# A change to a kernel

A Trainium2 kernel in raw Bass. Each change is traced through the code before it is run; then its result is given, and at the end why.

## The inputs

From the reference program:

~~~python
kernel_name = 'mk_conv_preact_d4_conv_nhwc256_r2_0079f7'
~~~

The reference program's inputs, by name, type and shape:

~~~text
x: float32 [4, 96, 96, 128]
L0_conv_W_qkv: float32 [128, 384]
L0_conv_b_qkv: float32 [384]
L0_conv_W_proj: float32 [128, 128]
L0_conv_b_proj: float32 [128]
L1_conv_w: float32 [3, 3, 4, 128]
L1_conv_b: float32 [128]
L1_conv_gamma: float32 [128]
L1_conv_beta: float32 [128]
L2_conv_w1: float32 [1, 1, 128, 32]
L2_conv_b1: float32 [1, 1, 1, 32]
L2_conv_w2: float32 [3, 3, 128, 32]
L2_conv_b2: float32 [1, 1, 1, 32]
L2_conv_w3: float32 [1, 1, 128, 1]
L2_conv_b3: float32 [1, 1, 1, 1]
L3_conv_w1: float32 [1, 1, 128, 32]
L3_conv_b1: float32 [1, 1, 1, 32]
L3_conv_w2: float32 [3, 3, 128, 32]
L3_conv_b2: float32 [1, 1, 1, 32]
L3_conv_w3: float32 [1, 1, 128, 1]
L3_conv_b3: float32 [1, 1, 1, 1]
~~~

## The kernel

This version passes the check below. Parts that the changes do not touch are left out, as marked.

~~~python
from contextlib import ExitStack
import numpy as np
import concourse.bass as bass
from concourse import mybir
F32 = mybir.dt.float32
F32R = mybir.dt.float32r
ALU = mybir.AluOpType
ACT = mybir.ActivationFunctionType
AX = mybir.AxisListType
P = 128
SIDE = 96
IMG = SIDE * SIDE
BANK = 512
HEADS, HD, WIN = 8, 16, 64
QUAD = 4 * WIN
# ... lines 16 to 19 left out
TR = 4
TILE = TR * SIDE
TILES = IMG // TILE
PITCH = SIDE + 2
# ... lines 24 to 31 left out
    rows, own = np.arange(OUT_P), np.arange(2 * P - CB)
# ... lines 33 to 50 left out
def wait(eng, sem, n):
    if not isinstance(n, int) or n > 0:
        eng.wait_ge(sem, n)
class Chain:
    def __init__(self, eng, sem):
        self.eng, self.sem, self.n = eng, sem, 0
# ... lines 57 to 60 left out
class Shared:
# ... lines 62 to 70 left out
        self.bank = [self.psum[:, i, :] for i in range(8)]
    def sb(self, ctx, name, shape, dt=F32):
        return ctx.enter_context(self.nc.sbuf_tensor(name, shape, dt))
    def sem(self, name):
        self.sems.append(self.nc.alloc_semaphore(name=name))
        return self.sems[-1]
# ... lines 77 to 82 left out
def split_product(nc, out, w_hi, w_lo, x_hi, x_lo, start=True, stop=True):
    nc.tensor.matmul(out, w_hi, x_hi, start=start, stop=False)
    nc.tensor.matmul(out, w_hi, x_lo, start=False, stop=False)
    return nc.tensor.matmul(out, w_lo, x_hi, start=False, stop=stop)
def as_f32(ap):
    return ap.bitcast(F32)
# ... lines 89 to 100 left out
        block = ctx.enter_context(nc.Block())
        @block.sync
        def _(sp):
            sp.dma_start(sh.const[:, :], const_dram).then_inc(const_in, 16)
            with sp.Fori(0, rounds) as g:
                for i in range(LOAD_RING):
                    sp.wait_ge(turned, g * CHUNKS + 2 * i + 2)
                    sp.dma_start(raw[:, i], x_v[:, i, :, bass.ds(g, 1), :].rearrange("p t g c -> p (t g) c"))\
                        .then_inc(raw_in[i], 16)
# ... lines 110 to 125 left out
        def _(act):
            act.sem_inc(kept, CHUNKS)
            with act.Fori(0, rounds) as g:
                for n in range(CHUNKS):
                    chunk = g * CHUNKS + n
                    act.wait_ge(turned, chunk + 1 + CHUNKS)
                    nc.scalar.activation(sh.x[:, bass.ds(chunk * BANK, BANK)], sh.bank[n][:, :],
                                         ACT.Copy).then_inc(kept, 1)
        @block.vector
        def _(dve):
            with dve.Fori(0, rounds) as g:
                for n in range(CHUNKS):
                    chunk = g * CHUNKS + n
                    dve.wait_ge(kept, chunk + 1 + CHUNKS)
                    nc.vector.bn_stats(sh.stats[:, bass.ds(chunk * 6, 6)],
                                       sh.x[:, bass.ds(chunk * BANK, BANK)]).then_inc(counted, 1)
# ... lines 142 to 149 left out
def group_norm_stage(sh, tag, chunks, centre_only=False):
# ... lines 151 to 154 left out
        chain, asked, rooted = sh.sem(f"{tag}_chain"), sh.sem(f"{tag}_asked"), sh.sem(f"{tag}_rooted")
# ... lines 156 to 158 left out
        block = ctx.enter_context(nc.Block())
        @block.tensor
        def _(pe):
            pe.wait_ge(to_average, 1)
            nc.tensor.matmul(mean_ps, gavg, t3[:, :], start=True, stop=True).then_inc(averaged, 1)
            pe.wait_ge(to_average, 2)
            nc.tensor.matmul(var_ps, gavg, t2[:, :], start=True, stop=True).then_inc(averaged, 1)
        @block.scalar
        def _(act):
            act.wait_ge(asked, 1)
            nc.scalar.activation(t2[:, :], t1[:, :], ACT.Sqrt).then_inc(rooted, 1)
# ... lines 170 to 195 left out
        self.first = b == r == 0
# ... lines 197 to 205 left out
def attention_stage(sh, w_dram, b_dram, tables_dram, x_rows):
    nc, B = sh.nc, sh.images
    with ExitStack() as ctx:
# ... lines 209 to 212 left out
        bias = sh.sb(ctx, "at_bias", [P, 6])
# ... lines 214 to 225 left out
        top = [sh.sb(ctx, f"at_top{p}", [P, HEADS]) for p in range(2)]
# ... lines 227 to 247 left out
        block = ctx.enter_context(nc.Block())
# ... lines 249 to 254 left out
            def spread(q, i):
                sp.wait_ge(s["k_r"], q + 1)
                if not is_prologue(q):
                    sp.wait_ge(s["scores"], q - 1)
                for h in range(HEADS):
                    sp.dma_start(k_bd[i][HD * h:HD * (h + 1), h % (HEADS // 2), :],
                                 k_r[i][HD * h:HD * (h + 1), :]).then_inc(kbd_in[i], 16)
# ... lines 262 to 400 left out
        def _(dve):
# ... lines 402 to 407 left out
            dve.sem_inc(s["shifted"], 2)
# ... lines 409 to 418 left out
            def step(n, j, row):
                i = j % 2
                dve.wait_ge(s["scores"], n + 1)
                for p in range(2):
                    src = ps_s[:, :, QUAD * p:QUAD * (p + 1)].rearrange("p b (h m) -> p b h m", m=WIN)
                    out = prob[i][p][:, :, :].rearrange("p (b h) m -> p b h m", b=2)
                    split = [P, 2, HEADS // 2, WIN]
                    dve.wait_ge(s["turned"], n * 2 + p + 1)
                    if row.masked:
                        table = tables[:, T_LIM:T_LIM + WIN].unsqueeze(1).unsqueeze(1).broadcast_to(split)
                        nc.vector.tensor_tensor(out, src, table, ALU.min).then_inc(s["limited"], 1)
                        src = out
# ... lines 431 to 462 left out
        def _(pe):
# ... lines 464 to 470 left out
            def project_in(q, i):
# ... lines 472 to 475 left out
                for m in (2, 3, 0, 1):
                    out = (ps_q, ps_k)[m // 2][:, m % 2 * QUAD:(m % 2 + 1) * QUAD]
                    cols = slice(m * P, (m + 1) * P)
# ... lines 479 to 556 left out
FIT = 6
SPAN = FIT + 2
CB = 16
BLOCKS_C = P // CB
GROUPS = SIDE // FIT
HALF = GROUPS // 2
ROW_AT = (0, 1, 7, 2, 3, 4, 5, 6)
OUT_P = FIT * CB
# ... lines 565 to 567 left out
def row_copy(sh, x_rows, b, n):
    image = sh.x[:, b * IMG:(b + 1) * IMG].rearrange("p (r c) -> p r c", c=SIDE)
    r = ROW_AT[n] if n < SPAN else (0, SPAN - 1)[n - SPAN]
    g0, g1 = (1 if r == 0 else 0), (GROUPS - 1 if r == SPAN - 1 else GROUPS)
    top = FIT * g0 - 1 + r
    if n >= SPAN:
        g0, g1, top = (0, 1, 0) if r == 0 else (GROUPS - 1, GROUPS, SIDE - 1)
    return (x_rows[b, ROW_AT.index(r), :, g0:g1, :], image[:, top:top + FIT * (g1 - g0 - 1) + 1:FIT, :])
def conv1_stage(sh, w_dram, b_dram, x_rows, y_dram):
# ... lines 577 to 580 left out
    with ExitStack() as ctx:
        w_hi = sh.sb(ctx, "c1_w_hi", [P, BLOCKS_C, 3, OUT_P], F32R)
        w_lo = sh.sb(ctx, "c1_w_lo", [P, BLOCKS_C, 3, OUT_P], F32R)
        bias = sh.sb(ctx, "c1_bias", [OUT_P, BLOCKS_C])
# ... lines 585 to 593 left out
        s = {n: sh.sem(f"c1_{n}") for n in (
            "w_in", "b_in", "gathered", "w_hi", "w_lo", "chain", "picked", "spread", "tables", "zeroed", "padded", "hi", "lo",
            "conv", "y_kept", "counted")}
        x_in, y_out = ([sh.sem(f"c1_{n}{i}") for i in range(2)] for n in ("x_in", "y_out"))
# ... lines 598 to 602 left out
        block = ctx.enter_context(nc.Block())
        @block.sync
        def _(sp):
            sp.dma_start(w, w_dram).then_inc(s["w_in"], 16)
            sp.dma_start(bias[:, :], b_dram).then_inc(s["b_in"], 16)
            def load(u):
                if u >= units:
                    return
                b, cb = where(u)
                if u >= 2:
                    sp.wait_ge(s["lo"], 2 * (u - 1))
                if u == (B - 1) * BLOCKS_C:
                    sp.wait_ge(s["gathered"], 16 * ROW_COPIES)
# ... lines 616 to 628 stand in the diff
                             y[0:OUT_P, u % 2, :, :].rearrange("p g x -> p (g x)")).then_inc(y_out[u % 2], 16)
            for i in range(2):
                sp.wait_ge(y_out[i], 16 * (units // 2))
        @block.gpsimd
        def _(pool):
            nc.gpsimd.memset(as_f32(ring_hi[:, :, :, :]), 0.0)
            nc.gpsimd.memset(as_f32(ring_lo[:, :, :, :]), 0.0).then_inc(s["zeroed"], 1)
            pool.wait_ge(s["zeroed"], 1)
            pool.wait_ge(s["tables"], 1)
            for u in range(units):
                pool.wait_ge(x_in[u % 2], 16 * (u // 2 + 1))
                for n, (r, g) in enumerate(((0, 0), (SPAN - 1, GROUPS - 1))):
                    part = slice(CB * ROW_AT.index(r), CB * (ROW_AT.index(r) + 1))
                    wait(pool, s["padded"], 2 * u + n)
# ... lines 643 to 645 left out
        def _(act):
            act.wait_ge(s["w_in"], 16)
            for cb in range(BLOCKS_C):
                nc.scalar.activation(w_hi[:, cb], w[:, cb], ACT.Copy).then_inc(s["w_hi"], 1)
# ... lines 650 to 652 left out
            def hi(h):
# ... lines 654 to 660 left out
                nc.scalar.activation(ring_hi[:, h % C1_RING, :, 1:1 + SIDE],
                                     raw[:, u % 2, h % 2 * HALF:(h % 2 + 1) * HALF, :], ACT.Identity,
                                     bias=minus[:, column(u)]).then_inc(s["hi"], 1)
            def keep_y(t):
# ... lines 665 to 672 left out
                nc.scalar.activation(y[0:OUT_P, u % 2, g:g + 4, :],
                                     sh.bank[t % C1_BANKS][0:OUT_P, 0:TILE].rearrange("p (g c) -> p g c", c=SIDE),
                                     ACT.Identity, scale=scale[0:OUT_P, column(u)],
                                     bias=bias[:, cb:cb + 1]).then_inc(s["y_kept"], 1)
# ... lines 677 to 683 left out
        def _(dve):
# ... lines 685 to 696 left out
            def lo(h):
# ... lines 698 to 720 left out
        def _(pe):
# ... lines 722 to 743 left out
def batch_norm_stage(sh, gb_dram, y_dram, x_dram):
# ... lines 745 to 750 left out
    with ExitStack() as ctx:
# ... lines 752 to 762 left out
        block = ctx.enter_context(nc.Block())
# ... lines 764 to 773 left out
        def _(sp):
            sp.dma_start(gb[:, :], gb_dram).then_inc(s["gb_in"], 16)
            def load(m):
                if m < halves:
                    g = m % 2 * APPLY_G
                    sp.dma_start(y[:, m % 3], y_dram[m // 2, :, :, g:g + APPLY_G, :]).then_inc(y_in[m % 3], 16)
# ... lines 780 to 788 left out
        def _(pe):
            pe.wait_ge(s["chain"], BLOCKS_C + 1)
            nc.tensor.matmul(mean_ps, sh.const[0:OUT_P, C_SAME:C_SAME + OUT_P], mean[:, :], start=True,
                             stop=True).then_inc(s["averaged"], 1)
            pe.wait_ge(s["chain"], BLOCKS_C + 5)
            for cb in range(BLOCKS_C):
                at = C_OWN + P - CB - CB * cb
                last = nc.tensor.matmul(total_ps, sh.const[0:OUT_P, at:at + P], both[:, cb, :],
                                        start=cb == 0, stop=cb == BLOCKS_C - 1)
            last.then_inc(s["averaged"], 1)
        @block.gpsimd
        def _(pool):
            for n in range(chunks):
                if by_pool(n):
                    pool.wait_ge(s["relu"], n + 1)
                    nc.gpsimd.tensor_tensor(rows_of(n), rows_of(n), y[:, n // FIT % 3, n % FIT, :, :], ALU.add)\
                        .then_inc(s["by_pool"], 1)
        @block.scalar
        def _(act):
            act.wait_ge(s["asked"], 1)
            nc.scalar.activation(t2[:, :], t1[:, :], ACT.Sqrt).then_inc(s["rooted"], 1)
            act.wait_ge(s["ready"], 1)
            for n in range(chunks):
                m = n // FIT
                act.wait_ge(y_in[m % 3], 16 * (m // 3 + 1))
                yt = y[:, m % 3, n % FIT, :, :]
                nc.scalar.activation(yt, yt, ACT.Relu, scale=scale[:, 0:1], bias=shift[:, 0:1]).then_inc(s["relu"], 1)
        @block.vector
        def _(dve):
# ... lines 818 to 835 left out
            nc.vector.tensor_tensor(shift[:, :], gb[:, 1:2], t1[:, :], ALU.subtract).then_inc(s["ready"], 1)
            for n in range(chunks):
                if not by_pool(n):
                    dve.wait_ge(s["relu"], n + 1)
                    nc.vector.tensor_tensor(rows_of(n), rows_of(n), y[:, n // FIT % 3, n % FIT, :, :], ALU.add)\
                        .then_inc(s["by_dve"], 1)
                if n % FIT == FIT - 1:
                    m = n // FIT
                    added(dve, m)
# ... lines 845 to 852 stand in the diff
IMG_STRIPS = TILES // STRIP_T
# ... lines 854 to 868 stand in the diff
    nc = sh.nc
    strips = sh.images * IMG_STRIPS
    tiles = strips * STRIP_T
    with ExitStack() as ctx:
        def sb(name, shape, dt=F32):
# ... lines 874 to 911 stand in the diff
                nc.tensor.transpose(sh.bank[0][0:32, 0:P], w[:, W_1:W_1 + 32],
                                    sh.const[:, C_ID:C_ID + P]).then_inc(s["pe_chain"], 1)
# ... lines 914 to 923 stand in the diff
                nc.tensor.matmul(bias_ps, m1[:, :], sh.gshift[:, 0:sh.images], start=True,
                                 stop=True).then_inc(s["pe_chain"], 1)
            @block.vector
            def _(dve):
# ... lines 928 to 942 stand in the diff
                    link(nc.vector.tensor_scalar(m1_f[:, b, :], m1[:, :], sh.gscale[:, b:b + 1], None, ALU.mult))
                link(nc.vector.tensor_copy(m1_hi[:, :, :], m1_f[:, :, :]))
                link(nc.vector.tensor_tensor(m1_lo[:, :, :], m1_f[:, :, :], as_f32(m1_hi[:, :, :]), ALU.subtract))
                dve.wait_ge(s["pe_chain"], 6)
                link(nc.vector.tensor_scalar(bias1[:, :], bias_ps, c1[:, 0:1], None, ALU.add))
# ... lines 948 to 957 left out
                link(nc.vector.tensor_tensor_scan(d2[:, :], d0[:, :], d1[:, :], w[:, W_B3:W_B3 + 1],
                                                  ALU.mult, ALU.add))
                link(nc.vector.tensor_tensor(d2[:, :], d2[:, :], sh.const[:, C_ID:C_ID + P], ALU.mult))
                link(nc.vector.reduce_sum(c3[:, :], d2[:, :], AX.X))
                link(nc.vector.tensor_scalar(scale1[:, :], sh.gscale[:, 0:sh.images], 1.0, None, ALU.add))
# ... lines 963 to 987 stand in the diff
        result = sh.stats[:, 0:TILE]
        inner = slice(1, 1 + SIDE)
        def grid(ap):
            return ap.rearrange("p (g c) -> p g c", c=SIDE)
        def acc(k):
            return ps_z[k % Z_BANKS][:, 0:TILE]
        def first(k):
            return k % IMG_STRIPS == 0
        def final(k):
            return k % IMG_STRIPS == IMG_STRIPS - 1
        def image(k):
            return slice(k // IMG_STRIPS, k // IMG_STRIPS + 1)
# ... lines 1000 to 1020 stand in the diff
            return 0 <= t < tiles
        steps = range(-2, strips + 6)
        block = ctx.enter_context(nc.Block())
        @block.sync
        def _(sp):
            def load(k):
# ... lines 1027 to 1032 stand in the diff
                    sp.wait_ge(relu[q], k + 1)
                    if k >= ROWS_RING:
                        sp.wait_ge(s["f"], STRIP_T * (k - ROWS_RING + 1))
# ... lines 1036 to 1049 stand in the diff
                        sp.wait_ge(s["updated"], STRIP_T * (k + 1))
                        sp.dma_start(x_dram[:, k * STRIP:(k + 1) * STRIP], x[:, k % X_RING, :])\
# ... lines 1052 to 1058 left out
            load(1)
            for k in steps:
                turn(k - 5, 3)
                if k >= 0:
# ... lines 1063 to 1077 stand in the diff
                    pool.wait_ge(s["x_hi"], t + 1)
                    wait(pool, s["s1"], t - 1)
                    nc.gpsimd.tensor_tensor(x_lo[t % 2][:, :], x_tile(t), as_f32(x_hi[t % 2][:, :]),
                                            ALU.subtract).then_inc(s["x_lo"], 1)
                    pool.wait_ge(s["x_lo"], t + 1)
# ... lines 1083 to 1113 stand in the diff
                    if t % STRIP_T == 0:
                        act.wait_ge(x_in[k % 3], 16 * (k // 3 + 1))
                    wait(act, s["s1"], t - 1)
                    wait(act, s["x_lo"], t - 1)
                    nc.scalar.activation(x_hi[t % 2][:, :], x_tile(t), ACT.Copy).then_inc(s["x_hi"], 1)
            def keep_a(t):
                if not has_tile(t):
# ... lines 1121 to 1140 stand in the diff
                        done = k - R_RING[q]
# ... lines 1142 to 1195 stand in the diff
                dve.wait_ge(s["f"], u + 1)
                dve.wait_ge(s["x_scaled"], u + 1)
                if out_dram is None:
                    xt = x_tile(u)
                    nc.vector.tensor_tensor(xt, xt, ps_f, ALU.add).then_inc(s["updated"], 1)
                    dve.wait_ge(s["updated"], u + 1)
                    nc.vector.bn_stats(sh.stats[:, u * 6:(u + 1) * 6], xt).then_inc(s["counted"], 1)
                else:
                    wait(dve, s["out_turned"], u)
                    nc.vector.tensor_tensor(result, x_tile(u), ps_f, ALU.add).then_inc(s["updated"], 1)
            def keep_out(u):
# ... lines 1207 to 1288 stand in the diff
                if out_dram is not None and has_tile(u):
                    pe.wait_ge(s["updated"], u + 1)
                    wait(pe, s["out_kept"], u)
                    for q in range(TILE // P):
# ... lines 1293 to 1295 left out
                t = at + TILE_LEAD
# ... lines 1297 to 1303 stand in the diff
                u = at - TURN_LAG
                if has_tile(u):
                    k, i = u // STRIP_T, u % STRIP_T * TR
# ... lines 1307 to 1309 left out
                    wait(pe, s["updated"], u)
                    nc.tensor.matmul(grid(ps_f), m3[:, :], rows[:, k % ROWS_RING, i:i + TR, :], start=True,
                                     stop=True).then_inc(s["f"], 1)
# ... lines 1313 to 1322 stand in the diff
                fold(k - 4, 2)
                mix(at + 3)
def program(nc, x, const, at_w, at_b, at_tables, c1_w, c1_b, bn, w2, w3, out):
    images = x.shape[0] // IMG
    with ExitStack() as ctx:
        sh = Shared(nc, ctx, images)
        y = nc.dram_tensor("y", [images, P, FIT, GROUPS, SIDE], F32, kind="Internal").ap()
        x_rows = nc.dram_tensor("x_rows", [images, SPAN, P, GROUPS, SIDE], F32, kind="Internal").ap()
# ... lines 1331 to 1346 left out
def row_taps(w):
    w = np.asarray(w).reshape(3, 3, 4, BLOCKS_C, CB // 4, 4)
    out = np.zeros((SPAN, CB // 4, 4, BLOCKS_C, 3, FIT, CB // 4, 4), np.float32)
    for at, r in enumerate(ROW_AT):
        for i in range(FIT):
            if 0 <= r - i <= 2:
# ... lines 1353 to 1374 stand in the diff
    out[:, W_1:W_1B] = w1
    out[:32, W_1B:W_B1] = w1.reshape(4, 32, 32).transpose(1, 0, 2).reshape(32, P)
    out[:32, W_B1] = b1.reshape(32)
    out[:, W_B2] = np.tile(b2.reshape(32), 4)
# ... lines 1379 to 1385 stand in the diff
    from concourse.bass_utils import run_bass_kernel_spmd
    x = np.asarray(inputs["x"])
    images = x.shape[0]
    wq, bq = np.asarray(inputs["L0_conv_W_qkv"]), np.asarray(inputs["L0_conv_b_qkv"])
# ... lines 1390 to 1396 left out
    arrays = {
# ... lines 1398 to 1403 left out
        "c1_b": np.tile(np.asarray(inputs["L1_conv_b"]).reshape(BLOCKS_C, CB).T, (FIT, 1)),
# ... lines 1405 to 1410 left out
    args = [nc.dram_tensor(k, v.shape, F32, kind="ExternalInput").ap() for k, v in arrays.items()]
    args.append(nc.dram_tensor("out", arrays["in_x"].shape, F32, kind="ExternalOutput").ap())
# ... lines 1413 to 1415 left out
~~~

## The check

Each version is built for the chip and then run in the instruction-level simulator with its race detector on. The run must end, and the outputs must be finite and agree with the reference within bounds. A version can fail by a data race, a semaphore race, a deadlock, NaN or inf, wrong values, a read of memory that it has not written, or a refusal by the build. The simulator fills memory that was never written with NaN and refuses most reads of bytes that still belong to an earlier tile.

## Change 1, to the kernel above

~~~diff
--- before.py
+++ after.py
@@ -616,13 +616,13 @@
                 sp.dma_start(raw[:, u % 2, :, :].rearrange("p g c -> p (g c)"),
                              x_rows[b, :, CB * cb:CB * (cb + 1)].rearrange("r c g x -> r c (g x)"))\
                     .then_inc(x_in[u % 2], 16)
-            load(0)
-            load(1)
+            for u in range(3):
+                load(u)
             for u in range(units):
+                load(u + 3)
                 if u < ROW_COPIES:
                     to, source = row_copy(sh, x_rows, B - 1, u)
                     sp.dma_start(to, source).then_inc(s["gathered"], 16)
-                load(u + 2)
                 b, cb = where(u)
                 sp.wait_ge(s["y_kept"], 4 * (u + 1))
                 sp.dma_start(y_dram[b, CB * cb:CB * (cb + 1)].rearrange("c i g x -> i c (g x)"),
@@ -845,8 +845,8 @@
                     for t in range(m * per_half, (m + 1) * per_half):
                         nc.vector.bn_stats(sh.stats[:, t * 6:(t + 1) * 6],
                                            sh.x[:, t * TILE:(t + 1) * TILE]).then_inc(s["counted"], 1)
-W_1, W_1B, W_B1, W_B2, W_3R, W_3C, W_B3, W_E, W_D, W_H, W_END = (
-    0, 32, 160, 161, 162, 290, 291, 292, 1156, 2308, 3460)
+W_1, W_1B, W_B1, W_B2, W_3R, W_3C, W_B3, W_SMALL = 0, 32, 160, 161, 162, 290, 291, 292
+W_E, W_D, W_END = W_SMALL, W_SMALL + 9 * 32, W_SMALL + 9 * 32 + 9 * P
 STRIP_T = 4
 STRIP = STRIP_T * TILE
 STRIP_ROWS = STRIP_T * TR
@@ -854,15 +854,14 @@
 BLOCKS = 4
 Z_BANKS = 5
 X_RING = 9
-A_RING = 2
-A_F = 8
+A_RING = 3
+GROUP_RING = 3 * STRIP_T
 OLD_RING = (2, 3, 4)
 R_RING = (5, 3, 3, 2)
 ROWS_RING = 2
 TURN_LAG = 22
 TILE_LEAD = 5
-STENCIL = [(i, dx) for i in (0, 1, 2, 3, -1, 4) for dx in range(3)]
-PARTS = (STENCIL[:4], STENCIL[4:11], STENCIL[11:])
+TAPS = [(dy, dx) for dy in (0, -1, 1) for dx in range(3)]
 def block_rows(i):
     return slice(32 * i, 32 * (i + 1))
 def stack_stage(sh, tag, w_dram, x_dram, out_dram=None):
@@ -874,38 +873,35 @@
             return sh.sb(ctx, f"{tag}_{name}", shape, dt)
         m1_hi, m1_lo = sb("m1_hi", [P, sh.images, P], F32R), sb("m1_lo", [P, sh.images, P], F32R)
         m3 = sb("m3", [P, P])
-        e_hi, e_lo = sb("e_hi", [P, 3, 9 * 32], F32R), sb("e_lo", [P, 3, 9 * 32], F32R)
-        d_hi, d_lo = sb("d_hi", [P, 3, 3, P], F32R), sb("d_lo", [P, 3, 3, P], F32R)
-        h_hi, h_lo = sb("h_hi", [P, 3, 3, P], F32R), sb("h_lo", [P, 3, 3, P], F32R)
+        taps = sb("taps", [P, W_END - W_SMALL])
+        e = taps[:, 0:W_D - W_E].rearrange("p (y x m) -> p y x m", y=3, x=3)
+        d = taps[:, W_D - W_E:W_END - W_E].rearrange("p (i x m) -> p i x m", i=3, x=3)
         b2, bias1, scale1, shift3 = sb("b2", [P, 1]), *(sb(n, [P, sh.images]) for n in ("bias1", "scale1", "shift3"))
         zero = sb("zero", [P, SIDE])
         s = {n: sh.sem(f"{tag}_{n}") for n in (
-            "w_in", "chain", "pe_chain", "split", "z_zeroed", "a_zeroed", "x_hi", "x_lo", "s1", "a_hi", "a_lo",
+            "w_in", "taps_in", "chain", "pe_chain", "grids_zeroed", "a_zeroed", "x_hi", "x_lo", "s1", "a",
             "top", "bottom", "z", "f", "x_scaled", "updated", "counted")}
-        conv, delta_f, delta_hi, delta_lo, next_hi, next_lo, prev_hi, prev_lo = (
+        conv, delta, lower, upper, shifted, old_kept = (
             [sh.sem(f"{tag}_{n}{i}") for i in range(3)] for n in (
-                "conv", "delta_f", "delta_hi", "delta_lo", "next_hi", "next_lo", "prev_hi", "prev_lo"))
+                "conv", "delta", "lower", "upper", "shifted", "old_kept"))
         relu = [sh.sem(f"{tag}_relu{q}") for q in range(BLOCKS)]
         x_in = [sh.sem(f"{tag}_x_in{i}") for i in range(3)]
         x_out = [sh.sem(f"{tag}_x_out{i}") for i in range(2)]
-        old_in = [[sh.sem(f"{tag}_old{q}_in{i}") for i in range(2)] for q in range(3)]
         rows_in = [[sh.sem(f"{tag}_rows{q}_in{i}") for i in range(2)] for q in range(BLOCKS)]
         if out_dram is not None:
             s.update({n: sh.sem(f"{tag}_{n}") for n in ("out_turned", "out_kept")})
         with ExitStack() as prep:
-            w = sh.sb(prep, f"{tag}_w", [P, W_END])
-            d = sh.sb(prep, f"{tag}_d", [32, 4, P + 1])
+            w = sh.sb(prep, f"{tag}_w", [P, W_SMALL])
+            dm = sh.sb(prep, f"{tag}_dm", [32, 4, P + 1])
             d0, d1, d2, m1 = (sh.sb(prep, f"{tag}_d{i}", [P, P]) for i in range(4))
             m1_f = sh.sb(prep, f"{tag}_m1_f", [P, sh.images, P])
             c1, c3 = sh.sb(prep, f"{tag}_c1", [P, 1]), sh.sb(prep, f"{tag}_c3", [P, 1])
             bias_ps = sh.bank[5][:, 0:sh.images]
-            weights = [(hi, lo, w[:, at:at + n].rearrange("p (i t m) -> p i t m", i=3, t=3))
-                       for hi, lo, at, n in ((d_hi, d_lo, W_D, 9 * P), (h_hi, h_lo, W_H, 9 * P))]
-            weights.append((e_hi, e_lo, w[:, W_E:W_E + 27 * 32].rearrange("p (t m) -> p t m", t=3)))
             block = prep.enter_context(nc.Block())
             @block.sync
             def _(sp):
-                sp.dma_start(w[:, :], w_dram).then_inc(s["w_in"], 16)
+                sp.dma_start(w[:, :], w_dram[:, 0:W_SMALL]).then_inc(s["w_in"], 16)
+                sp.dma_start(taps[:, :], w_dram[:, W_SMALL:W_END]).then_inc(s["taps_in"], 16)
             @block.tensor
             def _(pe):
                 pe.wait_ge(s["w_in"], 16)
@@ -914,10 +910,10 @@
                 for i in range(3):
                     pe.wait_ge(s["chain"], 2 + 2 * i)
                     nc.tensor.matmul(sh.bank[1 + i][0:32, 0:P + 1], w[0:32, W_1B + 32 * i:W_1B + 32 * (i + 1)],
-                                     d[:, i, :], start=True, stop=True).then_inc(s["pe_chain"], 1)
+                                     dm[:, i, :], start=True, stop=True).then_inc(s["pe_chain"], 1)
                 pe.wait_ge(s["chain"], 8)
                 for i in range(4):
-                    last = nc.tensor.transpose(sh.bank[4][:, 32 * i:32 * (i + 1)], d[:, i, 0:P],
+                    last = nc.tensor.transpose(sh.bank[4][:, 32 * i:32 * (i + 1)], dm[:, i, 0:P],
                                                sh.const[0:32, C_ID:C_ID + 32])
                 last.then_inc(s["pe_chain"], 1)
                 pe.wait_ge(s["chain"], 13)
@@ -928,15 +924,15 @@
                 link = Chain(dve, s["chain"])
                 dve.wait_ge(s["w_in"], 16)
                 dve.wait_ge(s["pe_chain"], 1)
-                link(nc.vector.tensor_copy(d[:, 0, 0:P], sh.bank[0][0:32, 0:P]))
-                link(nc.vector.tensor_copy(d[:, 0, P:P + 1], w[0:32, W_B1:W_B1 + 1]))
+                link(nc.vector.tensor_copy(dm[:, 0, 0:P], sh.bank[0][0:32, 0:P]))
+                link(nc.vector.tensor_copy(dm[:, 0, P:P + 1], w[0:32, W_B1:W_B1 + 1]))
                 for i in range(3):
                     dve.wait_ge(s["pe_chain"], 2 + i)
-                    link(nc.vector.tensor_tensor(d[:, i + 1, :], d[:, i, :], sh.bank[1 + i][0:32, 0:P + 1], ALU.add))
+                    link(nc.vector.tensor_tensor(dm[:, i + 1, :], dm[:, i, :], sh.bank[1 + i][0:32, 0:P + 1], ALU.add))
                     own = slice(32 * i, 32 * (i + 1))
-                    link(nc.vector.tensor_tensor(d[:, i + 1, own], d[:, i + 1, own], d[:, 0, own], ALU.subtract))
+                    link(nc.vector.tensor_tensor(dm[:, i + 1, own], dm[:, i + 1, own], dm[:, 0, own], ALU.subtract))
                 for i in range(4):
-                    link(nc.vector.tensor_copy(c1[32 * i:32 * (i + 1), :], d[:, i, P:P + 1]))
+                    link(nc.vector.tensor_copy(c1[32 * i:32 * (i + 1), :], dm[:, i, P:P + 1]))
                 dve.wait_ge(s["pe_chain"], 5)
                 link(nc.vector.tensor_copy(m1[:, :], sh.bank[4][:, 0:P]))
                 for b in range(sh.images):
@@ -963,25 +959,11 @@
                 link(nc.vector.tensor_scalar(shift3[:, :], sh.gshift[:, 0:sh.images], c3[:, 0:1], None, ALU.add))
                 link(nc.vector.tensor_copy(b2[:, :], w[:, W_B2:W_B2 + 1]))
                 link(nc.vector.memset(zero[:, :], 0.0))
-                dve.wait_ge(s["split"], 1)
-                for hi, lo, src in weights:
-                    link(nc.vector.tensor_tensor(lo[:], src, as_f32(hi[:]), ALU.subtract))
-                for i in (1, 2):
-                    link(nc.vector.memset(as_f32(h_lo[block_rows(i), :, :, :]), 0.0))
-            @block.scalar
-            def _(act):
-                act.wait_ge(s["w_in"], 16)
-                for hi, lo, src in weights:
-                    last = nc.scalar.activation(hi[:], src, ACT.Copy)
-                last.then_inc(s["split"], 1)
         x = sb("x", [P, X_RING, STRIP])
         x_hi, x_lo = ([sb(f"x_{n}{i}", [P, TILE], F32R) for i in range(2)] for n in ("hi", "lo"))
-        a_f = sb("a_f", [P, A_F // STRIP_T, STRIP_ROWS, SIDE])
-        a_hi, a_lo = (sb(f"ring_a_{n}", [P, A_RING, STRIP_ROWS + 2, PITCH], F32R) for n in ("hi", "lo"))
+        a = sb("a", [P, A_RING, STRIP_ROWS + 2, PITCH])
         old = [sb(f"old{q}", [P, OLD_RING[q], TILE]) for q in range(3)]
-        delta = sb("delta", [P, 2, TILE])
-        z_hi, z_lo = ([sb(f"ring_z{i}_{n}", [P, 2 * STRIP_T, PITCH], F32R) for i in range(3)] for n in ("hi", "lo"))
-        edge = [sb(f"edge{i}", [P, 2, STRIP_T, PITCH], F32R) for i in range(3)]
+        above, below = ([sb(f"{n}{i}", [P, GROUP_RING, PITCH]) for i in range(3)] for n in ("above", "below"))
         r = [sb(f"r{q}", [P, R_RING[q], TILE]) for q in range(BLOCKS)]
         rows = sb("rows", [P, ROWS_RING, STRIP_ROWS, SIDE])
         ps_z, ps_a, ps_f, ps_out = sh.bank[0:Z_BANKS], sh.bank[5][:, 0:TILE], sh.bank[6][:, 0:TILE], sh.bank[7][:, 0:TILE]
@@ -1000,21 +982,16 @@
         def x_tile(t):
             return x[:, t // STRIP_T % X_RING, t % STRIP_T * TILE:(t % STRIP_T + 1) * TILE]
         def groups(k):
-            return STRIP_T * (k % 2), STRIP_T * (k % 2) + STRIP_T
-        def neighbours(k):
-            lo, hi = groups(k)
-            up = [] if first(k) else [((k - 1) % 2, slice(0, STRIP_T - 1), slice(groups(k - 1)[0] + 1, groups(k - 1)[1])),
-                                      ((k - 1) % 2, slice(STRIP_T - 1, STRIP_T), slice(lo, lo + 1))]
-            if not first(k) and k % 2:
-                up = [((k - 1) % 2, slice(0, STRIP_T), slice(1, STRIP_T + 1))]
-            if final(k):
-                up += [(k % 2, slice(0, STRIP_T - 1), slice(lo + 1, hi)), (k % 2, slice(STRIP_T - 1, STRIP_T), None)]
-            if k % 2:
-                down = [(1, slice(0, STRIP_T), slice(lo - 1, hi - 1))]
-            else:
-                before = None if first(k) else slice(2 * STRIP_T - 1, 2 * STRIP_T)
-                down = [(0, slice(1, STRIP_T), slice(lo, hi - 1)), (0, slice(0, 1), before)]
-            return up, down
+            base = STRIP_T * k % GROUP_RING
+            return slice(base, base + STRIP_T)
+        def pieces(g0, g1, by):
+            out = []
+            while g0 < g1:
+                n = min(g1 - g0, GROUP_RING - g0 % GROUP_RING, GROUP_RING - (g0 + by) % GROUP_RING)
+                at, to = g0 % GROUP_RING, (g0 + by) % GROUP_RING
+                out.append((slice(to, to + n), slice(at, at + n)))
+                g0 += n
+            return out
         def has(k):
             return 0 <= k < strips
         def has_tile(t):
@@ -1027,6 +1004,7 @@
                 if has(k):
                     if k >= X_RING:
                         sp.wait_ge(x_out[(k - X_RING) % 2], 16 * ((k - X_RING) // 2 + 1))
+                    wait(sp, s["x_hi"], STRIP_T * (k - 3) + 1)
                     sp.dma_start(x[:, k % X_RING, :], x_dram[:, k * STRIP:(k + 1) * STRIP]).then_inc(x_in[k % 3], 16)
             def turn(k, q):
                 if has(k):
@@ -1036,14 +1014,6 @@
                     for i in range(BLOCKS):
                         sp.dma_start(rows[block_rows(q), k % ROWS_RING, i::TR, :],
                                      grid(r[q][block_rows(i), k % R_RING[q], :])).then_inc(rows_in[q][k % 2], 16)
-            def keep_old(k, q):
-                if has(k):
-                    sp.wait_ge(s["a_hi"], STRIP_T * (k + 1))
-                    if k >= OLD_RING[q]:
-                        sp.wait_ge(delta_f[q], k - OLD_RING[q] + 1)
-                    for i in range(BLOCKS):
-                        sp.dma_start(grid(old[q][block_rows(i), k % OLD_RING[q], :]),
-                                     a_f[block_rows(q), k % 2, i::TR, :]).then_inc(old_in[q][k % 2], 16)
             def store(k):
                 if has(k):
                     if out_dram is None:
@@ -1063,15 +1033,12 @@
                     load(k + 2)
                 for q in (1, 0, 2):
                     turn(k - 4, q)
-                for q in range(3):
-                    keep_old(k + 1, q)
                 store(k - 6)
             for i in range(2):
                 sp.wait_ge(x_out[i], 16 * ((strips + 1 - i) // 2))
         @block.gpsimd
         def _(pool):
-            nc.gpsimd.memset(as_f32(a_hi[:]), 0.0)
-            nc.gpsimd.memset(as_f32(a_lo[:]), 0.0).then_inc(s["a_zeroed"], 1)
+            nc.gpsimd.memset(a[:], 0.0).then_inc(s["a_zeroed"], 1)
             pool.wait_ge(s["a_zeroed"], 1)
             def low_x(t):
                 if has_tile(t):
@@ -1083,31 +1050,27 @@
                     at = image(t // STRIP_T)
                     nc.gpsimd.tensor_scalar(x_tile(t), x_tile(t), scale1[:, at], shift3[:, at], ALU.mult,
                                             ALU.add).then_inc(s["x_scaled"], 1)
-            def halo(k, row, src, edge_of_image, signal):
-                wait(pool, s["z"], k - 1)
-                for ring in (a_hi, a_lo):
-                    out = ring[:, k % A_RING, row, :]
-                    if edge_of_image:
-                        last = nc.gpsimd.memset(as_f32(out), 0.0)
-                    else:
-                        last = nc.gpsimd.tensor_copy(out, as_f32(ring[:, (k + 1) % A_RING, src, :]))
-                last.then_inc(s[signal], 1)
+            def halo(k, row, of, src, edge_of_image, signal):
+                wait(pool, s["z"], k - A_RING + 1)
+                out = a[:, k % A_RING, row, :]
+                if edge_of_image:
+                    nc.gpsimd.memset(out, 0.0).then_inc(s[signal], 1)
+                else:
+                    nc.gpsimd.tensor_copy(out, a[:, of % A_RING, src, :]).then_inc(s[signal], 1)
             for k in steps:
                 for p in range(STRIP_T):
                     if p == 0 and has(k):
                         if not final(k):
-                            pool.wait_ge(s["a_hi"], STRIP_T * (k + 1) + 1)
-                            pool.wait_ge(s["a_lo"], STRIP_T * (k + 1) + 1)
-                        halo(k, STRIP_ROWS + 1, 1, final(k), "bottom")
+                            pool.wait_ge(s["a"], STRIP_T * (k + 1) + 1)
+                        halo(k, STRIP_ROWS + 1, k + 1, 1, final(k), "bottom")
                     low_x(STRIP_T * k + p + TILE_LEAD + 1)
                     if p == 3 and has(k + 2):
-                        pool.wait_ge(s["a_hi"], STRIP_T * (k + 2))
-                        pool.wait_ge(s["a_lo"], STRIP_T * (k + 2))
-                        halo(k + 2, 0, STRIP_ROWS, first(k + 2), "top")
+                        pool.wait_ge(s["a"], STRIP_T * (k + 2))
+                        halo(k + 2, 0, k + 1, STRIP_ROWS, first(k + 2), "top")
         @block.scalar
         def _(act):
             act.wait_ge(s["a_zeroed"], 1)
-            act.wait_ge(s["z_zeroed"], 1)
+            act.wait_ge(s["grids_zeroed"], 1)
             def high_x(t):
                 if has_tile(t):
                     k = t // STRIP_T
@@ -1121,20 +1084,16 @@
                     return
                 k, at = t // STRIP_T, t % STRIP_T * TR
                 act.wait_ge(s["s1"], t + 1)
-                if t % STRIP_T == 0 and k >= 2:
-                    act.wait_ge(s["z"], k - 1)
-                    act.wait_ge(s["top"], k)
-                    for q in range(3):
-                        act.wait_ge(old_in[q][k % 2], 64 * (k // 2))
-                wait(act, s["a_lo"], t - A_F + 1)
-                bias = bias1[:, image(k)]
-                nc.scalar.activation(a_f[:, k % 2, at:at + TR, :], grid(ps_a), ACT.Relu, bias=bias)
-                nc.scalar.activation(a_hi[:, k % A_RING, 1 + at:1 + at + TR, inner], grid(ps_a), ACT.Relu,
-                                     bias=bias).then_inc(s["a_hi"], 1)
+                if t % STRIP_T == 0 and k >= A_RING:
+                    act.wait_ge(s["z"], k - A_RING + 1)
+                    act.wait_ge(s["top"], k - A_RING + 2)
+                    act.wait_ge(old_kept[2], k - A_RING + 1)
+                nc.scalar.activation(a[:, k % A_RING, 1 + at:1 + at + TR, inner], grid(ps_a), ACT.Relu,
+                                     bias=bias1[:, image(k)]).then_inc(s["a"], 1)
             def keep_r(k, q):
                 if has(k):
                     if q < 3:
-                        act.wait_ge(delta_f[q], k + 1)
+                        act.wait_ge(delta[q], k + 1)
                     else:
                         act.wait_ge(conv[2], k + 1)
                     if k >= R_RING[q]:
@@ -1142,54 +1101,45 @@
                         act.wait_ge(rows_in[q][done % 2], 64 * (done // 2 + 1))
                     nc.scalar.activation(r[q][:, k % R_RING[q], :], acc(k), ACT.Relu,
                                          bias=b2[:, 0:1]).then_inc(relu[q], 1)
-            def high_delta(k, i, e):
+            def spread(k, i):
                 if not has(k):
                     return
-                act.wait_ge(delta_f[i], k + 1)
+                act.wait_ge(delta[i], k + 1)
                 wait(act, conv[i], k - 1)
-                wait(act, prev_hi[i], k)
-                lo, hi = groups(k)
-                nc.scalar.activation(z_hi[i][:, lo:hi, inner], grid(delta[:, e % 2, :]), ACT.Copy)\
-                    .then_inc(delta_hi[i], 1)
-                act.wait_ge(delta_hi[i], k + 1)
-                up, down = neighbours(k)
-                for to, rows_, signal in ((up, block_rows(0), next_hi[i]), (down, block_rows(3), prev_hi[i])):
-                    for n, (slot, at, src) in enumerate(to):
-                        from_ = zero[rows_, :].unsqueeze(1) if src is None else as_f32(z_hi[i][rows_, src, inner])
-                        last = nc.scalar.activation(edge[i][rows_, slot, at, inner], from_, ACT.Copy)
-                        if at.stop == STRIP_T and to is up or to is down and n == len(to) - 1:
-                            last.then_inc(signal, 1)
+                nc.scalar.activation(above[i][0:96, groups(k), inner], below[i][0:96, groups(k), inner], ACT.Copy)\
+                    .then_inc(lower[i], 1)
+                to_next = pieces(STRIP_T * k, STRIP_T * (k + 1) - int(final(k)), 1)
+                for to, at in to_next:
+                    last = nc.scalar.activation(above[i][96:128, to, inner], below[i][96:128, at, inner], ACT.Copy)
+                if final(k):
+                    to = STRIP_T * (k + 1) % GROUP_RING
+                    last = nc.scalar.activation(above[i][96:128, to, inner], zero[96:128, :], ACT.Copy)
+                last.then_inc(upper[i], 1)
             for k in steps:
-                for p in range(STRIP_T):
-                    at = STRIP_T * k + p
-                    if p == 1:
-                        high_delta(k - 2, 1, 3 * k)
-                        keep_r(k - 2, 1)
-                    if p == 2:
-                        high_delta(k - 3, 2, 3 * k + 1)
-                        keep_r(k - 3, 2)
-                    if p == 3:
-                        high_delta(k, 0, 3 * k + 2)
-                        keep_r(k, 0)
-                        keep_r(k - 4, 3)
-                    keep_a(at + TILE_LEAD)
-                    high_x(at + TILE_LEAD + 1)
+                at = STRIP_T * k
+                spread(k - 2, 1)
+                keep_a(at + TILE_LEAD)
+                high_x(at + TILE_LEAD + 1)
+                keep_r(k - 2, 1)
+                keep_a(at + TILE_LEAD + 1)
+                high_x(at + TILE_LEAD + 2)
+                spread(k - 3, 2)
+                keep_a(at + TILE_LEAD + 2)
+                high_x(at + TILE_LEAD + 3)
+                keep_r(k - 3, 2)
+                spread(k, 0)
+                keep_r(k, 0)
+                keep_r(k - 4, 3)
+                keep_a(at + TILE_LEAD + 3)
+                high_x(at + TILE_LEAD + 4)
         @block.vector
         def _(dve):
             for i in range(3):
-                nc.vector.memset(as_f32(z_hi[i][:]), 0.0)
-                nc.vector.memset(as_f32(z_lo[i][:]), 0.0)
-                last = nc.vector.memset(as_f32(edge[i][:]), 0.0)
-            last.then_inc(s["z_zeroed"], 1)
-            dve.wait_ge(s["z_zeroed"], 1)
+                nc.vector.memset(above[i][:], 0.0)
+                last = nc.vector.memset(below[i][:], 0.0)
+            last.then_inc(s["grids_zeroed"], 1)
+            dve.wait_ge(s["grids_zeroed"], 1)
             dve.wait_ge(s["a_zeroed"], 1)
-            def low_a(t):
-                if has_tile(t):
-                    k, at = t // STRIP_T, t % STRIP_T * TR
-                    dve.wait_ge(s["a_hi"], t + 1)
-                    to = (slice(None), k % A_RING, slice(1 + at, 1 + at + TR), inner)
-                    nc.vector.tensor_tensor(a_lo[to], a_f[:, k % 2, at:at + TR, :], as_f32(a_hi[:])[to],
-                                            ALU.subtract).then_inc(s["a_lo"], 1)
             def update(u):
                 if not has_tile(u):
                     return
@@ -1207,82 +1157,92 @@
                 if out_dram is not None and has_tile(u):
                     dve.wait_ge(s["out_turned"], u + 1)
                     nc.vector.tensor_copy(x_tile(u), ps_out).then_inc(s["out_kept"], 1)
-            def low_delta(k, i, e):
+            def keep_old(k, q, parts):
+                if not has(k):
+                    return
+                dve.wait_ge(s["a"], STRIP_T * (k + 1))
+                wait(dve, delta[q], k - OLD_RING[q] + 1)
+                for i in parts:
+                    last = nc.vector.tensor_copy(grid(old[q][block_rows(i), k % OLD_RING[q], :]),
+                                                 a[block_rows(q), k % A_RING, 1 + i:1 + i + 3 * TR + 1:TR, inner])
+                if parts[-1] == BLOCKS - 1:
+                    last.then_inc(old_kept[q], 1)
+            def find_delta(k, i):
                 if not has(k):
                     return
                 if i:
                     dve.wait_ge(conv[i - 1], k + 1)
                 else:
                     dve.wait_ge(s["z"], k + 1)
-                dve.wait_ge(old_in[i][k % 2], 64 * (k // 2 + 1))
-                nc.vector.scalar_tensor_tensor(delta[:, e % 2, :], acc(k), b2[:, 0:1], old[i][:, k % OLD_RING[i], :],
-                                               ALU.add, ALU.subtract).then_inc(delta_f[i], 1)
-                lo, hi = groups(k)
-                wait(dve, prev_lo[i], k)
-                dve.wait_ge(delta_hi[i], k + 1)
-                dve.wait_ge(delta_f[i], k + 1)
-                nc.vector.tensor_tensor(z_lo[i][:, lo:hi, inner], grid(delta[:, e % 2, :]),
-                                        as_f32(z_hi[i][:, lo:hi, inner]), ALU.subtract).then_inc(delta_lo[i], 1)
-                dve.wait_ge(delta_lo[i], k + 1)
-                up, down = neighbours(k)
-                for to, of, into, signal in ((up, 0, 1, next_lo[i]), (down, 3, 2, prev_lo[i])):
-                    for n, (slot, at, src) in enumerate(to):
-                        from_ = zero[block_rows(of), :].unsqueeze(1) if src is None else \
-                            as_f32(z_lo[i][block_rows(of), src, inner])
-                        last = nc.vector.tensor_copy(edge[i][block_rows(into), slot, at, inner], from_)
-                        if at.stop == STRIP_T and to is up or to is down and n == len(to) - 1:
-                            last.then_inc(signal, 1)
+                wait(dve, conv[i], k - 2)
+                dve.wait_ge(old_kept[i], k + 1)
+                nc.vector.scalar_tensor_tensor(below[i][:, groups(k), inner], grid(acc(k)), b2[:, 0:1],
+                                               grid(old[i][:, k % OLD_RING[i], :]), ALU.add, ALU.subtract)\
+                    .then_inc(delta[i], 1)
+            def shift_below(k, i):
+                if not has(k):
+                    return
+                dve.wait_ge(lower[i], k + 1)
+                for to, at in pieces(STRIP_T * k + int(first(k)), STRIP_T * (k + 1), -1):
+                    last = nc.vector.tensor_copy(below[i][0:32, to, inner], above[i][0:32, at, inner])
+                if final(k):
+                    last = nc.vector.tensor_copy(below[i][0:32, groups(k).stop - 1, inner], zero[0:32, :])
+                last.then_inc(shifted[i], 1)
             for k in steps:
-                for p in range(STRIP_T):
-                    at = STRIP_T * k + p
-                    if p == 1:
-                        low_delta(k - 2, 1, 3 * k)
-                    if p == 2:
-                        low_delta(k - 3, 2, 3 * k + 1)
-                    if p == 3:
-                        low_delta(k, 0, 3 * k + 2)
-                    low_a(at + TILE_LEAD)
-                    update(at - TURN_LAG)
-                    keep_out(at - TURN_LAG - 1)
+                at = STRIP_T * k - TURN_LAG
+                find_delta(k - 2, 1)
+                keep_old(k, 0, (0, 1))
+                shift_below(k - 2, 1)
+                keep_old(k, 0, (2, 3))
+                update(at)
+                keep_out(at - 1)
+                keep_old(k, 1, (0, 1))
+                update(at + 1)
+                keep_out(at)
+                find_delta(k - 3, 2)
+                keep_old(k, 1, (2, 3))
+                shift_below(k - 3, 2)
+                update(at + 2)
+                keep_out(at + 1)
+                keep_old(k, 2, (0, 1))
+                find_delta(k, 0)
+                keep_old(k, 2, (2, 3))
+                shift_below(k, 0)
+                update(at + 3)
+                keep_out(at + 2)
         @block.tensor
         def _(pe):
+            pe.wait_ge(s["taps_in"], 16)
             def dense(k, part):
                 if not has(k):
                     return
                 if part == 0:
-                    pe.wait_ge(s["a_lo"], STRIP_T * (k + 1))
-                    pe.wait_ge(s["top"], k + 1)
+                    pe.wait_ge(s["a"], STRIP_T * (k + 1))
                     if k >= Z_BANKS:
                         pe.wait_ge(relu[3], k - Z_BANKS + 1)
+                if part == 1:
+                    pe.wait_ge(s["top"], k + 1)
                 if part == 2:
                     pe.wait_ge(s["bottom"], k + 1)
-                for i, dx in PARTS[part]:
-                    lhs = slice(32 * (4 - i), 32 * (4 - i) + P)
-                    at = (slice(None), k % A_RING, slice(1 + i, 1 + i + 3 * TR + 1, TR), slice(dx, dx + SIDE))
-                    last = split_product(nc, grid(acc(k)), e_hi[:, dx, lhs], e_lo[:, dx, lhs], a_hi[at], a_lo[at],
-                                         start=(i, dx) == STENCIL[0], stop=(i, dx) == STENCIL[-1])
+                for dy, dx in TAPS[3 * part:3 * part + 3]:
+                    for c in range(BLOCKS):
+                        rows_ = slice(1 + c + dy, 1 + c + dy + 3 * TR + 1, TR)
+                        last = nc.tensor.matmul(grid(acc(k)[block_rows(c), :]), e[:, dy + 1, dx, :],
+                                                a[:, k % A_RING, rows_, dx:dx + SIDE], start=(dy, dx) == TAPS[0],
+                                                stop=(dy, dx) == TAPS[-1], skip_group_check=True)
                 if part == 2:
                     last.then_inc(s["z"], 1)
             def fold(k, i):
                 if not has(k):
                     return
-                pe.wait_ge(delta_lo[i], k + 1)
+                pe.wait_ge(upper[i], k + 1)
+                pe.wait_ge(shifted[i], k + 1 if final(k) else k + 2)
                 pe.wait_ge(relu[i], k + 1)
-                lo, hi = groups(k)
-                out = grid(acc(k))
                 for dx in range(3):
-                    cols = slice(dx, dx + SIDE)
-                    for weight, value in ((d_hi, z_hi), (d_hi, z_lo), (d_lo, z_hi)):
-                        nc.tensor.matmul(out, weight[:, i, dx, :], value[i][:, lo:hi, cols], start=False,
-                                         stop=False, skip_group_check=True)
-                pe.wait_ge(next_hi[i], k + 1)
-                pe.wait_ge(next_lo[i], k + 1)
-                pe.wait_ge(prev_hi[i], k + 1)
-                pe.wait_ge(prev_lo[i], k + 1)
-                for dx in range(3):
-                    for weight in (h_hi, h_lo):
-                        last = nc.tensor.matmul(out, weight[:, i, dx, :], edge[i][:, k % 2, :, dx:dx + SIDE],
-                                                start=False, stop=dx == 2 and weight is h_lo, skip_group_check=True)
+                    for part, of in ((slice(0, 64), above), (slice(64, 128), below)):
+                        last = nc.tensor.matmul(grid(acc(k)[part, :]), d[:, i, dx, part],
+                                                of[i][:, groups(k), dx:dx + SIDE], start=False, stop=dx == 2,
+                                                skip_group_check=True)
                 last.then_inc(conv[i], 1)
             def mix(at):
                 u = at - TURN_LAG - 1
@@ -1297,7 +1257,7 @@
                 if has_tile(t):
                     pe.wait_ge(s["x_hi"], t + 1)
                     pe.wait_ge(s["x_lo"], t + 1)
-                    wait(pe, s["a_hi"], t)
+                    wait(pe, s["a"], t)
                     b = t // TILES
                     split_product(nc, ps_a, m1_hi[:, b, :], m1_lo[:, b, :], x_hi[t % 2][:, :],
                                   x_lo[t % 2][:, :]).then_inc(s["s1"], 1)
@@ -1313,10 +1273,10 @@
             for k in steps:
                 at = STRIP_T * k
                 dense(k, 0)
+                fold(k - 2, 0)
                 mix(at)
-                fold(k - 2, 0)
+                dense(k, 1)
                 mix(at + 1)
-                dense(k, 1)
                 fold(k - 3, 1)
                 mix(at + 2)
                 dense(k, 2)
@@ -1353,22 +1313,16 @@
                 for group in range(CB // 4):
                     out[at, group, :, :, :, i, group] = w[r - i, :, :, :, group].transpose(1, 2, 0, 3)
     return out.reshape(P, BLOCKS_C, 3, OUT_P)
-def shifted_taps(w2):
+def block_taps(w2):
     w2 = w2.reshape(3, 3, 4, 32, 32)
-    e = np.zeros((P, 3, 9, 32), np.float32)
+    e = w2.transpose(2, 3, 0, 1, 4).reshape(P, 9 * 32)
     d = np.zeros((4, 32, 3, 3, 4, 32), np.float32)
-    h = np.zeros((4, 32, 3, 3, 4, 32), np.float32)
-    for dy in (-1, 0, 1):
-        e[:, :, 4 - dy] = w2[1 + dy].transpose(1, 2, 0, 3).reshape(P, 3, 32)
-        taps = w2[1 + dy, :, :3].transpose(2, 1, 0, 3)
-        for i in range(4):
-            if 0 <= i + dy < 4:
-                d[i + dy, :, :, :, i] = taps
-        if dy:
-            to = 3 if dy == 1 else 0
-            for i in (0, 1) if dy == 1 else (2, 3):
-                h[i, :, :, :, to] = taps
-    return e.reshape(P, -1), d.reshape(P, -1), h.reshape(P, -1)
+    for c in range(4):
+        row = (0, 1, 2, -1) if c < 2 else (4, 1, 2, 3)
+        for block in range(4):
+            if abs(row[block] - c) <= 1:
+                d[block, :, :, :, c] = w2[row[block] - c + 1, :, :3].transpose(2, 1, 0, 3)
+    return e, d.reshape(P, -1)
 def pack_stack(w1, b1, w2, b2, w3, b3):
     out = np.zeros((P, W_END), np.float32)
     w1, w3 = w1.reshape(P, 32), w3.reshape(P)
@@ -1379,7 +1333,7 @@
     out[:, W_3R:W_3C] = w3[None]
     out[:, W_3C] = w3
     out[:, W_B3] = b3.reshape(1)
-    out[:, W_E:W_D], out[:, W_D:W_H], out[:, W_H:W_END] = shifted_taps(w2)
+    out[:, W_E:W_D], out[:, W_D:W_END] = block_taps(w2)
     return out
 def kernel(**inputs):
     import concourse.bacc as bacc
~~~

### Trace

1. Hunks in order.
 - conv1 `sp`: three loads before the loop, then `load(u + 3)` ahead of gather and store (`raw`, `x_in`, `lo`, `gathered`, `y_out`).
 - Weight layout: `W_SMALL`, `W_E`, `W_D`, `W_END`; `A_RING = 3`, `GROUP_RING = 12`, `TAPS`.
 - Stack buffers: `taps`, `a`, `above`, `below` replace the hi/lo splits, `a_f`, `edge` and `delta`; new semaphores `taps_in`, `a`, `delta`, `lower`, `upper`, `shifted`, `old_kept`.
 - Prep: `d` becomes `dm`, the ScalarE block goes, a second DMA fills `taps`.
 - `groups`, `pieces`; a new `x_hi` wait in `load`; the DMA `keep_old` moves to VectorE.
 - Pool halo; `keep_a`; `spread`; `find_delta`, `shift_below`; PE `dense`, `fold` and their order; host `block_taps`.

2. conv1: can the earlier load deadlock? `load(u)` waits `lo >= 2 * (u - 1)`, unit u-2 of the same `raw` slot, as before. At trip u, `load(u + 3)` needs unit u+1 converted, before store u is issued. Evacuating unit u+1 at most needs `y` slot (u+1)%2, emptied by store u-1, issued one trip earlier. The ring's exact waits are left out, but nothing up to unit u+1 needs store u.

3. Does `gathered` close? `row_copy` handles n = 0..9, and ten copies are issued by u=9. `ROW_COPIES` and B are left out. With ten copies and B=2, the old `load(8)` at u=6 would already block, so B is at least 3; then `load(16)` falls at u=13, after all ten.

4. Space and weights. Persistent bytes: `x` 55296, `x_hi/x_lo` 6144, `a` 21168, `old` 13824, grids 6·12·98·4 = 28224, `r` 19968, `rows` 12288, `taps` 5760, about 162.7 KB against about 204.7 KB for the same group before. Space shrinks. `taps` has 288+1152 = 1440 columns, equal to `W_END - W_SMALL`. PE starts with `pe.wait_ge(s["taps_in"], 16)`. The names `d` and `a` do not collide with prep, since `dm` takes the old uses.

5. Dense values. For output row c, ring rows are 1+c+dy+4g. c=0, dy=-1 gives 0,4,8,12; c=3, dy=1 gives 5,9,13,17, the bottom halo. `e[:, dy + 1, dx]` matches `transpose(2, 3, 0, 1, 4)`. Parts 0, 1, 2 are dy 0, -1, 1, so waits on `a`, `top`, `bottom` match the rows read. Does each `start` wipe its neighbour? Each c writes 32 partitions at 32c; the Trainium skill's PSUM page gives the clear as bank × quadrant, and all four starts touch different quadrants. K is 128 throughout, so row tiles do not differ. N is 384, legal.

6. Fold values. `above` must hold blocks 0,1,2 of group g and block 3 of g-1; `below`, blocks 1,2,3 and block 0 of g+1. The host rows `(0, 1, 2, -1)` and `(4, 1, 2, 3)` agree, with tap index input row minus c plus 1. Columns 0:64 go to output 0:64 and 64:128 to 64:128, at legal column starts.

7. Ring pieces. k=2, by 1: groups 8..10 to 9..11, then 11 to 0. k=3, by -1: 12 (slot 0) to 11, then slots 1..3 to 0..2. First strip starts at group 1. Last strip of an image (k=5): `to_next` covers 20..22 to 21..23, and zero goes to slot 24%12 = 0 of partitions 96:128; the next strip writes from slot 1. `below` slot 11, partitions 0:32, gets zero. Image edges hold; the first image's upper edge comes from the memset. Pads are never rewritten.

8. Grid hazards. Does `shift_below` overwrite data ScalarE still reads? It waits `lower[i]`, whose increment follows the read of `below[0:96]`; its copies touch only partitions 0:32, while the later upper copy reads 96:128. Does `spread(k)` hit a slot still folded? It writes slots of k and k+1, the latter that of k-2; `wait(act, conv[i], k - 1)` means folds through k-2 finished. `find_delta(k)` reuses k-3 after `conv >= k-2`. `fold(k)` needs block 0 of group 4k+4: `shifted >= k + 2`, or k+1 at an image end, where the next strip writes nothing back. VectorE reads of `above` precede its reuse through shifted, then conv.

9. `a` ring. Strip m reuses m-3. `z >= m-2` frees dense reads, including bottom halos up to m-3; `top >= m-1` covers top(m-2), which reads row 16 of m-3; `old_kept[2] >= m-2` covers q=2, and q=0,1 of that strip are earlier in VectorE's FIFO. Halo writes wait `z >= k-2`. The halo source is now `of % 3`, k+1 in both calls, with `a` waits 4(k+1)+1 for row 1 and 4(k+2) for row 16.

10. `old`. Rows 1+i+4g from block q land in block i. Reuse waits `delta[q] >= k - OLD_RING[q] + 1`; the read waits `old_kept[i] >= k+1`. A 32-partition VectorE copy between quadrants has one input, so the two-input hazard does not arise. `find_delta` has one PSUM tensor, one SBUF tensor.

11. PSUM `acc(k)`. VectorE reads, then `delta`; `keep_r` reads after it, then `relu`; `fold` waits `upper` and `relu`. The next VectorE read waits `conv`; bank reuse waits `relu[3] >= k-4`. No pair overlaps in a bank.

12. Deadlock, a middle step k. PE `dense(k,0)`: tiles through 4k+4 came from step k-1. `fold(k-2,0)` needs `shifted[0] >= k`, the shift of k-1 at the end of VectorE step k-1. Then `conv[0]` releases `find_delta(k-2,1)`, `spread(k-2,1)`, the shift. `mix(at)` releases `keep_a(4k+5)` and `update(at)`; `mix(at+1)` follows. `fold(k-3,1)` needs that shift of k-2, present; it releases `find_delta(k-3,2)` and `spread(k-3,2)`. `mix(at+2)` has `x_hi` for 4k+7, issued before that spread. `dense(k,2)` needs bottom k, whose tile 4k+4 exists; it releases `find_delta(k,0)` once `update(at+2)` has f. `fold(k-4,2)` needs the shift of k-3, then `keep_r(k-4,3)` proceeds. `keep_a(4k+8)` needs `mix(at+3)`, with tile 4k+8's `x_hi` already issued.

13. First and last trips. Step -2 reaches high_x(0), mix tile 0, keep_a(0), high_x(1); halo 0 is a memset after a wait at 0. The last strip is final, so no shift k+2 is demanded. `load(k+2)` waits `x_hi >= 4(k-1)+1`, well behind ScalarE; it orders reuse of `x_in[k % 3]`. SP `turn` still needs f only through 4k-21, from `mix(at+1)`. No cycle.

14. No fault is found. The riskiest new access is `fold` reading the shifted group boundary in `below`, closed by `pe.wait_ge(shifted[i], k + 1 if final(k) else k + 2)`. The left-out conv1 ring lines carry the remaining doubt. The forecast is a pass.

Verdict before the run: it passes the check (chance of passing: 85 in 100).

### Result

The version passed the check. It also gave the right result on a Trainium2 chip.

## Why change 1 passed

A near version failed with a semaphore race:

~~~text
SemaphoreRace: Activation (I-26623) waits for semaphore $144 l2_x_in0 >= 16, which can be met by SP (I-25345) (incremented it to 16) and also by SP (I-25351) (incremented it to 48): on hardware the wait may pass after either.
~~~

From that version to this one:

~~~diff
--- before.py
+++ after.py
@@ -1005,4 +1005,5 @@
                     if k >= X_RING:
                         sp.wait_ge(x_out[(k - X_RING) % 2], 16 * ((k - X_RING) // 2 + 1))
+                    wait(sp, s["x_hi"], STRIP_T * (k - 3) + 1)
                     sp.dma_start(x[:, k % X_RING, :], x_dram[:, k * STRIP:(k + 1) * STRIP]).then_inc(x_in[k % 3], 16)
             def turn(k, q):
~~~

The easiest break is the shared load semaphore: `load(k)` increments `x_in[k % 3]`, while ScalarE waits for `16 * (k // 3 + 1)`.

Before the change, SP's `keep_old(k + 1, q)` waited on `a_hi` for strip k+1, so SP could not run ahead of ScalarE. The change moves that copy to VectorE and removes the wait. SP then meets no compute wait until `turn(0, q)` at step 4, after `load(6)`. Loads 0, 3 and 6, all on `x_in[0]`, can be in flight together.

The near version lacks only `wait(sp, s["x_hi"], STRIP_T * (k - 3) + 1)`. Its message names `l2_x_in0 >= 16`, met by I-25345 (to 16) and I-25351 (to 48); these are likely loads 0 and 6.

With the line, `load(3)` needs `x_hi` 1 and `load(6)` needs 13. ScalarE increments each only after its wait for the previous load on that semaphore. The rule comes from the message. The Trainium skill's DMA page agrees: two DMAs in flight on one semaphore can satisfy a wait before the earlier one has landed.

The trace in hindsight. The forecast was right. Step 13 holds the deciding reason: "it orders reuse of `x_in[k % 3]`", with the correct threshold 4(k-1)+1. It never counted loads 0, 3 and 6 without that wait, nor tied the line to the removed `keep_old` waits. Step 14 ranked the `below` boundary in `fold` as riskiest; the near run shows the load semaphore was a real one.

Recounting gives 162672 bytes against 204672, and the piece slots, ring thresholds and tile lags agree.

Steps 2 and 3 rested on left-out lines: the conv1 ring waits, `ROW_COPIES` and B. The pass settles those doubts for this check, and the chip result was also right.

To carry over. When a change moves DMA copies off the issuing queue, list the waits that leave with them, then count how many later loads on one shared semaphore that queue can issue ordered neither after the consumer's wait for the first nor after the first's own increments.
